# One layer: self-attention, cross-attention over 1500 keys, and routed expert network

A Trainium2 kernel in raw Bass, and a series of changes to it. Each change is traced through the code, then its result is given.

The kernel runs three stages in turn: self-attention over pairs of batch rows, cross-attention of 32 rows against 1500 context positions, and a routed expert network. Each stage opens its own buffers and semaphores in an `ExitStack` and gives each engine it uses one program. In cross-attention, period `n` scores row `n` and starts its value products, finishes row `n - 1`, prepares the score maxima and values of row `m = n + 1`, and projects and rotates the keys of row `k = n + 2`, spread over twelve `kt` slots. The tensor engine does the products, the scalar engine the exponentials and copies, the vector engine the maxima and sine products, gpsimd the cosine products, key sums and query stacks, and the sync engine moves `kh` and `kl` into `kst`. Counting semaphores and two-slot buffers order all of this; a wait whose threshold is a Python integer of zero or less is left out.

## The inputs

The reference program's inputs, by name, type and shape:

~~~text
x: float32 [32, 56, 128]
ctx_1024: float32 [32, 1500, 128]
L0_attn_Wq: float32 [128, 128]
L0_attn_Wk: float32 [128, 128]
L0_attn_Wv: float32 [128, 128]
L0_attn_Wo: float32 [128, 128]
L0_xattn_wq: float32 [128, 128]
L0_xattn_bq: float32 [128]
L0_xattn_wk: float32 [128, 128]
L0_xattn_bk: float32 [128]
L0_xattn_wv: float32 [128, 128]
L0_xattn_bv: float32 [128]
L0_xattn_wo: float32 [128, 128]
L0_xattn_bo: float32 [128]
L0_ffn_w_router: float32 [8, 128]
L0_ffn_w_gate: float32 [256, 128]
L0_ffn_w_down: float32 [8, 128, 256]
~~~

## The kernel

This version passes the check below. Parts that the changes do not touch are left out, as marked.

~~~python
from contextlib import ExitStack
import concourse.bass as bass
from concourse import mybir
F32 = mybir.dt.float32
F32R = mybir.dt.float32r
U32 = mybir.dt.uint32
ALU = mybir.AluOpType
ACT = mybir.ActivationFunctionType
AX = mybir.AxisListType
B, T, D, H, S = 32, 56, 128, 16, 1500
DH = D // H
NT = B // 2
HALF = 64
HT = H * T
KT, NK = 125, 12
NE, FH = 8, 256
CAPACITY = -(-B * T * 5 // (NE * 4))
KC, NKC = 500, 3
NG = HT // 128
HG = 4
VW = DH + 1
EPS = 1e-5
PACK = [("ident", 128), ("causal", T), ("mask_nat", H), ("mask_split", H), ("mask_stack", HG), ("mask_m", NG),
# ... lines 24 to 26 left out
PACK_AT = {}
PACK_N = 0
# ... lines 29 to 31 left out
def wait(eng, sem, value):
    if isinstance(value, int) and value <= 0:
        return
    eng.wait_ge(sem, value)
def mid(ap, n):
    return ap.unsqueeze(1).broadcast_to([ap.shape[0], n, ap.shape[1]])
def last(ap, n):
    return ap.unsqueeze(len(ap.shape)).broadcast_to([*ap.shape, n])
def layer_norm(nc, dve, x, work, stats, s, base):
    n = [base]
    def step(ins):
        n[0] += 1
        ins.then_inc(s["ln"], 1)
        dve.wait_ge(s["ln"], n[0])
    step(nc.vector.tensor_reduce(stats[:, 0, :], x, AX.X, ALU.add))
    step(nc.vector.tensor_scalar(stats[:, 1, :], stats[:, 0, :], -1.0 / D, None, ALU.mult))
    step(nc.vector.tensor_tensor(work, x, last(stats[:, 1, :], D), ALU.add))
    return n, step
def build_self_attention(nc, x_dram, pack, xres, qh, q3, fresh):
    with ExitStack() as ctx:
        sb = lambda name, shape, dt=F32: ctx.enter_context(nc.sbuf_tensor(name, shape, dt))
        sem = lambda name: ctx.enter_context(nc.semaphore("a_" + name))
        bank = [ctx.enter_context(nc.psum_tensor(f"a_bank{i}", [128, 512], F32)) for i in range(8)]
        w = lambda name: pack[:, PACK_AT[name][0]:PACK_AT[name][1]]
        ident = w("ident")
        xc = sb("a_xc", [128, NT, D])
        sq = sb("a_sq", [128, NT, D])
        stats = sb("a_stats", [128, 6, NT])
        ytile = sb("a_ytile", [128, 2, D])
        yT = sb("a_yT", [128, 2, 128])
        prj = sb("a_prj", [128, 2, 256])
        vblk = sb("a_vblk", [128, 2, 2, H // 2, 2, DH])
        kblk = sb("a_kblk", [128, 2, 2, H, T])
        att = sb("a_att", [128, 2, H, HALF])
        small = sb("a_small", [128, 4, H])
        pT = sb("a_pT", [128, H // 2, 128])
        on = sb("a_on", [128, D])
        oT = sb("a_oT", [128, 128])
        y2T = sb("a_y2T", [128, NT, 128])
        qa = sb("a_qa", [128, B, T])
        qb = sb("a_qb", [128, B, T])
        ql = sb("a_ql", [128, B, T])
        names = ("x_in pads ln var_ready std_ready rstd ytile_ready yT_mm yT_copied prj_mm prj_copied kblk_ready s_mm "
                 "masked max_ready shifted exp_done pT_mm pT_copied pv_mm den_ready inv_ready on_ready oT_mm oT_copied "
# ... lines 76 to 79 left out
        def periods(eng, period):
            for p in range(-2, 2):
                period(p, p % 2)
            with eng.Fori(1, NT // 2 - 1) as it:
                for u in range(2):
                    period(2 * it + u, u)
            for p in range(NT - 2, NT):
                period(p, p % 2)
        def has(p):
            return not isinstance(p, int) or 0 <= p < NT
        @block.sync
        def _(sp):
            xv = x_dram.rearrange("(i two) t d -> two t i d", two=2)
            sp.wait_ge(s["pads"], 1)
            sp.dma_start(xres[0:T, :, :], xv[0]).then_inc(s["x_in"], 16)
            sp.dma_start(xres[HALF:HALF + T, :, :], xv[1]).then_inc(s["x_in"], 16)
            sp.wait_ge(s["q_high"], 1)
            for half in range(2):
                for g in range(4):
                    src = slice(64 * half + 16 * g, 64 * half + 16 * g + 16)
                    for quad in range(2):
                        dst = slice(32 * quad + 16 * half, 32 * quad + 16 * half + 16)
                        sp.dma_start(q3[dst, g, :, :], qh[src, :, :]).then_inc(s["q3_in"], 16)
            sp.wait_ge(s["q_low"], 1)
            for half in range(2):
                for g in range(4):
                    src = slice(64 * half + 16 * g, 64 * half + 16 * g + 16)
                    dst = slice(64 + 16 * half, 80 + 16 * half)
                    sp.dma_start(q3[dst, g, :, :], ql[src, :, :]).then_inc(s["q3_in"], 16)
            sp.wait_ge(s["q3_in"], 16 * 24)
        @block.gpsimd
        def _(pool):
            pool.wait_ge(s["pack_in"], 16)
            def period(p, u):
                q, b = p + 2, u % 2
                if has(q):
                    pool.wait_ge(s["prj_copied"], 3 * q + 1)
                    wait(pool, s["s_mm"], q - 1)
                    for a in range(2):
                        kT = prj[:, u, 128 + HALF * a:128 + HALF * a + T]
                        nc.gpsimd.tensor_tensor(kblk[:, b, a, :, :], mid(kT, H), last(w("mask_nat"), T),
                                                ALU.mult).then_inc(s["kblk_ready"], 1)
            periods(pool, period)
        @block.scalar
        def _(act):
            act.wait_ge(s["var_ready"], 1)
            nc.scalar.activation(stats[:, 3, :], stats[:, 2, :], ACT.Sqrt).then_inc(s["std_ready"], 1)
            def period(p, u):
                q, r = p + 2, p + 1
                if has(p):
                    act.wait_ge(s["pT_mm"], p + 1)
                    wait(act, s["pv_mm"], p)
                    for c in range(2):
                        ins = nc.scalar.activation(pT[:, 4 * c:4 * c + 4, :].rearrange("p h t -> p (h t)"),
                                                   bank[4 + c][:, :], ACT.Copy)
                    ins.then_inc(s["pT_copied"], 1)
                if has(q):
                    act.wait_ge(s["yT_mm"], q + 1)
                    wait(act, s["prj_mm"], q - 1)
                    nc.scalar.activation(yT[:, u % 2, :], bank[0][:, 0:128], ACT.Copy).then_inc(s["yT_copied"], 1)
                    act.wait_ge(s["prj_mm"], q + 1)
                    nc.scalar.activation(prj[:, u, :], bank[1][:, 0:256], ACT.Copy).then_inc(s["prj_copied"], 1)
                if has(r):
                    act.wait_ge(s["shifted"], r + 1)
                    a = att[:, (u + 1) % 2, :, 0:T]
                    nc.scalar.activation(a, a, ACT.Exp, scale=float(DH) ** -0.5).then_inc(s["exp_done"], 1)
                if has(p):
                    act.wait_ge(s["oT_mm"], p + 1)
                    wait(act, s["out_mm"], p)
                    nc.scalar.activation(oT[:, :], bank[6][:, 128:256], ACT.Copy).then_inc(s["oT_copied"], 1)
                if has(q):
                    wait(act, s["pv_mm"], q - 1)
                    for odd in range(2):
                        rows = slice(HALF * odd, HALF * odd + T)
                        nc.scalar.activation(
                            vblk[rows, u, :, :, odd, :].rearrange("p a j d -> p (a j) d"),
                            bank[1][rows, 256:512].rearrange("p (aj two d) -> p aj two d", two=2, d=DH)[:, :, odd, :],
                            ACT.Copy).then_inc(s["prj_copied"], 1)
            periods(act, period)
            act.wait_ge(s["var_ready"], 2)
            nc.scalar.activation(stats[:, 3, :], stats[:, 2, :], ACT.Sqrt).then_inc(s["std_ready"], 1)
            for c in range(4):
                act.wait_ge(s["y2T_mm"], c + 1)
                nc.scalar.activation(y2T[:, 4 * c:4 * c + 4, :].rearrange("p i t -> p (i t)"), bank[c][:, :],
                                     ACT.Copy).then_inc(s["y2T_copied"], 1)
            for c in range(4):
                act.wait_ge(s["q_mm"], c + 1)
                nc.scalar.activation(qa[:, 8 * c:8 * c + 8, :],
                                     bank[4 + c][:, :].rearrange("p (b t) -> p b t", t=HALF)[:, :, 0:T],
                                     ACT.Identity, bias=w("bq")).then_inc(s["q_biased"], 1)
            act.wait_ge(s["q_sum"], 1)
            nc.scalar.activation(qh[:, :, :].bitcast(F32R), qb[:, :, :], ACT.Copy).then_inc(s["q_high"], 1)
        @block.tensor
        def _(pe):
            pe.wait_ge(s["pack_in"], 16)
            def period(p, u):
                q, r, b = p + 2, p + 1, u % 2
                if has(p):
                    pe.wait_ge(s["exp_done"], p + 1)
                if has(p):
                    wait(pe, s["pT_copied"], p)
                    for h in range(H // 2):
                        ins = nc.tensor.transpose(bank[4 + h // 4][:, 128 * (h % 4):128 * (h % 4) + 128],
                                                  att[:, b, 2 * h:2 * h + 2, :].rearrange("p h t -> p (h t)"), ident)
                    ins.then_inc(s["pT_mm"], 1)
                if has(q):
                    pe.wait_ge(s["ytile_ready"], q + 1)
                    wait(pe, s["yT_copied"], q)
                    nc.tensor.transpose(bank[0][:, 0:128], ytile[:, b, :], ident).then_inc(s["yT_mm"], 1)
                if has(r):
                    pe.wait_ge(s["kblk_ready"], 2 * (r + 1))
                    wait(pe, s["masked"], r)
                    for hh in range(2):
                        for a in range(2):
                            ins = nc.tensor.matmul(
                                bank[2 + hh][HALF * a:HALF * a + T, 0:HT // 2],
                                prj[:, 1 - u, HALF * a:HALF * a + T],
                                kblk[:, (u + 1) % 2, a, 8 * hh:8 * hh + 8, :].rearrange("p h t -> p (h t)"),
                                start=True, stop=True)
                    ins.then_inc(s["s_mm"], 1)
                if has(q):
                    pe.wait_ge(s["yT_copied"], q + 1)
                    wait(pe, s["prj_copied"], 3 * q)
                    nc.tensor.matmul(bank[1][:, 0:128], w("Wq"), yT[:, b, :], start=True, stop=True)
                    nc.tensor.matmul(bank[1][:, 128:256], w("Wk"), yT[:, b, :], start=True, stop=True)
                    for a in range(2):
                        for half in (0, HALF):
                            ins = nc.tensor.matmul(bank[1][half:half + T, 256 + 128 * a:384 + 128 * a],
                                                   yT[:, b, HALF * a:HALF * a + T], w("Wv"), start=True, stop=True)
                    ins.then_inc(s["prj_mm"], 1)
                if has(p):
                    pe.wait_ge(s["pT_copied"], p + 1)
                    pe.wait_ge(s["prj_copied"], 3 * (p + 1))
                    wait(pe, s["oT_copied"], p)
                    for a in range(2):
                        for j in range(H // 2):
                            ins = nc.tensor.matmul(bank[6][HALF * a:HALF * a + T, 2 * DH * j:2 * DH * (j + 1)],
                                                   pT[:, j, HALF * a:HALF * a + T],
                                                   vblk[:, u, a, j, :, :].rearrange("p o d -> p (o d)"),
                                                   start=True, stop=True)
                    ins.then_inc(s["pv_mm"], 1)
                    pe.wait_ge(s["on_ready"], p + 1)
                    nc.tensor.transpose(bank[6][:, 128:256], on[:, :], ident).then_inc(s["oT_mm"], 1)
                    pe.wait_ge(s["oT_copied"], p + 1)
                    wait(pe, s["x_added"], p)
                    nc.tensor.matmul(bank[7][:, 0:128], oT[:, :], w("Wo"), start=True, stop=True)\
                        .then_inc(s["out_mm"], 1)
# ... lines 227 to 233 left out
            for c in range(4):
                pe.wait_ge(s["y2T_copied"], c + 1)
                nc.tensor.matmul(bank[4 + c][:, :], w("xwq"),
                                 y2T[:, 4 * c:4 * c + 4, :].rearrange("p i t -> p (i t)"),
                                 start=True, stop=True).then_inc(s["q_mm"], 1)
        @block.vector
        def _(dve):
# ... lines 241 to 259 left out
            def period(p, u):
                q, r, b = p + 2, p + 1, u % 2
                if has(q):
                    wait(dve, s["yT_mm"], q - 1)
                    at = bass.ds(q, 1) if not isinstance(q, int) else slice(q, q + 1)
                    nc.vector.tensor_tensor(ytile[:, b, :].unsqueeze(1), xc[:, at, :],
                                            last(stats[:, 5, at], D), ALU.mult).then_inc(s["ytile_ready"], 1)
                if has(p):
                    dve.wait_ge(s["exp_done"], p + 1)
                    nc.vector.tensor_reduce(small[:, 2, :], att[:, b, :, 0:T], AX.X, ALU.add).then_inc(s["den_ready"], 1)
                    dve.wait_ge(s["den_ready"], p + 1)
                    nc.vector.reciprocal(small[:, 3, :], small[:, 2, :]).then_inc(s["inv_ready"], 1)
                if has(r):
                    dve.wait_ge(s["s_mm"], r + 1)
                    wait(dve, s["pT_mm"], r - 1)
                    a = att[:, (u + 1) % 2, :, 0:T]
                    for hh in range(2):
                        ins = nc.vector.tensor_tensor(
                            a[:, 8 * hh:8 * hh + 8, :], bank[2 + hh][:, 0:HT // 2].rearrange("p (h t) -> p h t", t=T),
                            mid(w("causal"), 8), ALU.add)
                    ins.then_inc(s["masked"], 1)
                    dve.wait_ge(s["masked"], r + 1)
                    nc.vector.tensor_reduce(small[:, 0, :], a, AX.X, ALU.max).then_inc(s["max_ready"], 1)
                    dve.wait_ge(s["max_ready"], r + 1)
                    nc.vector.tensor_tensor(a, a, last(small[:, 0, :], T), ALU.subtract).then_inc(s["shifted"], 1)
                if has(p):
                    dve.wait_ge(s["pv_mm"], p + 1)
                    dve.wait_ge(s["inv_ready"], p + 1)
                    wait(dve, s["oT_mm"], p)
                    nc.vector.tensor_tensor(on[:, :].rearrange("p (h d) -> p h d", d=DH),
                                            bank[6][:, 0:128].rearrange("p (h d) -> p h d", d=DH),
                                            last(small[:, 3, :], DH), ALU.mult).then_inc(s["on_ready"], 1)
                    dve.wait_ge(s["out_mm"], p + 1)
                    at = bass.ds(p, 1) if not isinstance(p, int) else slice(p, p + 1)
                    nc.vector.tensor_tensor(xres[:, at, :], xres[:, at, :], bank[7][:, 0:128].unsqueeze(1),
                                            ALU.add).then_inc(s["x_added"], 1)
            periods(dve, period)
            dve.wait_ge(s["x_added"], NT)
# ... lines 298 to 305 left out
            dve.wait_ge(s["q_rot"], 1)
            nc.vector.tensor_tensor(qb[:, :, :], qb[:, :, :], ql[:, :, :], ALU.add).then_inc(s["q_sum"], 1)
            dve.wait_ge(s["q_high"], 1)
            nc.vector.tensor_tensor(ql[:, :, :], qb[:, :, :], qh[:, :, :], ALU.subtract).then_inc(s["q_low"], 1)
def build_cross_attention(nc, ctxT, rot, pack, qh, q3, oall):
    with ExitStack() as ctx:
        sb = lambda name, shape, dt=F32: ctx.enter_context(nc.sbuf_tensor(name, shape, dt))
        sem = lambda name: ctx.enter_context(nc.semaphore("b_" + name))
        psum = lambda name, shape: ctx.enter_context(nc.psum_tensor("b_" + name, shape, F32))
# ... lines 315 to 343 left out
        KDMA = 16 * 24
        NS, NM = 2 * NK, NG * NKC
        block = ctx.enter_context(nc.Block())
        def periods(eng, period):
            for n in range(-2, 2):
                period(n, n % 2, n // 2)
            with eng.Fori(1, B // 2 - 1) as it:
                for u in range(2):
                    period(2 * it + u, u, it)
            for n in range(B - 2, B + 1):
                period(n, n % 2, n // 2)
        def has(n):
            return not isinstance(n, int) or 0 <= n < B
        def row(n):
            return bass.ds(n, 1) if not isinstance(n, int) else slice(n, n + 1)
        @block.sync
        def _(sp):
            sp.dma_start(cx[:, 0, :], ctxT[0]).then_inc(ctx_in[0], 16)
            sp.dma_start(cx[:, 1, :], ctxT[1]).then_inc(ctx_in[1], 16)
            sp.dma_start(cosk[:, :], rot[0]).then_inc(s["rot_in"], 16)
            sp.dma_start(sink[:, :], rot[1]).then_inc(s["rot_in"], 16)
            def period(n, u, it):
                m, o = n + 1, 1 - u
                if has(n + 3):
                    nxt = ctxT[n + 3] if isinstance(n, int) else \
                        ctxT[bass.ds(sp.snap(n + 3), 1)].rearrange("o p s -> (o p) s")
                made, used = m + 1, 3 * (m + 1)
                if not isinstance(n, int):
                    made, used = sp.snap(made), sp.snap(used)
                if has(m):
                    sp.wait_ge(s["kh_done"], made)
                    for part_, dsts in (("h", (0, 64)), ("l", (32,))):
                        if part_ == "l":
                            sp.wait_ge(s["kl_done"], made)
                        src = kh[:, o, :] if part_ == "h" else kl
                        for half in range(2):
                            for g in range(4):
                                at = slice(64 * half + 16 * g, 64 * half + 16 * g + 16)
                                for d in dsts:
                                    sp.dma_start(kst[d + 16 * half:d + 16 * half + 16, o, g, :].bitcast(F32),
                                                 src[at, :].bitcast(F32)).then_inc(kst_in[o], 16)
                if has(n + 3) and (not isinstance(n, int) or n >= -1):
                    sp.wait_ge(s["v_mm"], used)
                    sp.wait_ge(s["k_mm"], used)
                    sp.dma_start(cx[:, o, :], nxt).then_inc(ctx_in[o], 16)
            for n in range(-2, 2):
                period(n, n % 2, n // 2)
            with sp.Fori(1, B // 2 - 2) as it:
                for u in range(2):
                    period(2 * it + u, u, it)
            for n in range(B - 4, B):
                period(n, n % 2, n // 2)
        @block.gpsimd
        def _(pool):
            nc.gpsimd.memset(kst[96:128, :, :, :].bitcast(F32), 1.0).then_inc(s["ones_ready"], 1)
            pool.wait_ge(s["ones_ready"], 2)
            pool.wait_ge(s["rot_in"], 32)
            def block_queries(n, b):
                wait(pool, s["maxs_mm"], NM * (n - 1))
                nc.gpsimd.tensor_tensor(qblk[:, b, :].rearrange("p (h t) -> p h t", t=T),
                                        qh[:, row(n), :].broadcast_to([128, H, T]),
                                        last(w("mask_split"), T), ALU.mult).then_inc(s["qblk_ready"], 1)
            def period(n, u, it):
                m, k, o = n + 1, n + 2, 1 - u
                if has(m):
                    wait(pool, s["s_mm"], NS * (m - 1))
                    for g in range(4):
                        nc.gpsimd.tensor_tensor(
                            qst[0:96, o, HG * T * g:HG * T * (g + 1)].rearrange("p (h t) -> p h t", t=T),
                            q3[:, g, row(m), :].broadcast_to([96, HG, T]),
                            last(w("mask_stack")[0:96], T), ALU.mult).then_inc(s["qst_ready"], 1)
                if has(k):
                    wait(pool, s["kl_done"], k)
                    wait(pool, s["kh_done"], k)
                    for q in range(NKC):
                        at = slice(KC * q, KC * (q + 1))
                        pool.wait_ge(s["k_copied"], NKC * k + q + 1)
                        nc.gpsimd.tensor_tensor(kr[:, at], kb[:, at], cosk[:, at], ALU.mult)\
                            .then_inc(s["cos_done"], 1)
                    pool.wait_ge(s["cos_done"], NKC * (k + 1))
                    pool.wait_ge(s["sin_done"], NKC * (k + 1))
                    nc.gpsimd.tensor_tensor(kr[:, :], kr[:, :], ks[:, :], ALU.add).then_inc(s["k_sum"], 1)
                    block_queries(k, u)
                    pool.wait_ge(s["kh_done"], k + 1)
                    wait(pool, kst_in[1 - u], KDMA * (it + u + 1))
                    nc.gpsimd.tensor_tensor(kl[:, :], kr[:, :], kh[:, u, :].bitcast(F32), ALU.subtract)\
                        .then_inc(s["kl_done"], 1)
            periods(pool, period)
        V_SLOT = {0: 0, 2: 1, 4: 2}
        K_SLOT = {1: 0, 3: 1, 5: 2}
        M_COUNT = [3, 3, 2, 3, 2, 3, 1, 2, 2]
        M_SLOT = [range(sum(M_COUNT[:i]), sum(M_COUNT[:i + 1])) for i in range(len(M_COUNT))]
        SIN_SLOT = {2: 0, 4: 1, 6: 2}
        ROW_SLOT = 9
        @block.scalar
        def _(act):
            def period(n, u, it):
                m, k, o = n + 1, n + 2, 1 - u
                for kt in range(NK):
                    if has(n):
                        wait(act, s["pv_mm"], NK * n + kt - 2)
                        for hh in range(2):
                            c = NS * n + 2 * kt + hh
                            act.wait_ge(s["s_mm"], c + 1)
                            nc.scalar.activation(prob[:, kt % 3, HT // 2 * hh:HT // 2 * (hh + 1)],
                                                 exp_bank[0:KT, (2 * kt + hh) % 3, 0:HT // 2],
                                                 ACT.Exp).then_inc(s["exp_done"], 1)
                    if kt == 1 and has(n - 1):
                        act.wait_ge(s["pv_mm"], NK * n)
                        wait(act, s["oT_mm"], n - 1)
                        nc.scalar.activation(osb[:, :, :, 0:T].rearrange("p j a t -> p (j a) t"),
                                             o_bank[:, :, :].rearrange("p j (a t) -> p (j a) t", t=T), ACT.Copy).then_inc(s["o_copied"], 1)
                    if kt in V_SLOT and has(m):
                        q = V_SLOT[kt]
                        act.wait_ge(s["v_mm"], 3 * m + q + 1)
                        wait(act, s["pv_mm"], NK * n)
                        if q == 0 and isinstance(n, int) and n <= 0:
                            act.wait_ge(s["ones_ready"], 2)
                        nc.scalar.activation(
                            v[:, o, 4 * q:4 * q + 4, :, 0:DH].rearrange("p k h d -> p (k h) d"),
                            v_bank[0:KT, :].rearrange("p (kh d) -> p kh d", d=DH), ACT.Copy).then_inc(s["v_copied"], 1)
                    if kt in K_SLOT and has(k):
                        q = K_SLOT[kt]
                        act.wait_ge(s["k_mm"], 3 * k + q + 1)
                        wait(act, s["cos_done"], NKC * (k - 1) + q + 1)
                        wait(act, s["sin_done"], NKC * (k - 1) + q + 1)
                        nc.scalar.activation(kb[:, KC * q:KC * (q + 1)], k_bank[:, 0:KC], ACT.Identity,
                                             bias=w("bk")).then_inc(s["k_copied"], 1)
                if has(k):
                    act.wait_ge(s["k_sum"], k + 1)
                    wait(act, s["maxs_mm"], NM * (k - 1))
                    wait(act, kst_in[u], KDMA * (it + 1))
                    nc.scalar.activation(kh[:, u, :], kr[:, :], ACT.Copy).then_inc(s["kh_done"], 1)
            periods(act, period)
        @block.tensor
        def _(pe):
            pe.wait_ge(s["ones_ready"], 2)
            def products(n, u, kt):
                pe.wait_ge(s["exp_done"], NS * n + 2 * kt + 2)
                if kt == 0:
                    pe.wait_ge(s["v_copied"], 3 * (n + 1))
                    wait(pe, s["o_copied"], n)
                for j in range(H // 2):
                    ins = nc.tensor.matmul(
                        o_bank[32 * (j % 4):32 * (j % 4) + 2 * VW, j // 4, 0:2 * T],
                        v[:, u, kt, 2 * j:2 * j + 2, :].rearrange("p h d -> p (h d)"),
                        prob[:, kt % 3, 2 * T * j:2 * T * (j + 1)],
                        start=(kt == 0 and j < 4), stop=(kt == NK - 1), skip_group_check=True)
                ins.then_inc(s["pv_mm"], 1)
            def period(n, u, it):
                m, k, o = n + 1, n + 2, 1 - u
                def maxima(c):
                    g, q = divmod(c, NKC)
                    if c == 0:
                        pe.wait_ge(s["kh_done"], m + 1)
                        pe.wait_ge(s["qblk_ready"], m + 1)
                    wait(pe, s["chunk_max"], NM * m + c - 1)
                    nc.tensor.matmul(max_bank[:, (o + c) % 2, 0:KC], qblk[:, o, 128 * g:128 * g + 128],
                                     kh[:, o, KC * q:KC * (q + 1)], start=True, stop=True)\
                        .then_inc(s["maxs_mm"], 1)
                for kt in range(NK):
                    chunks = list(M_SLOT[kt]) if kt < len(M_SLOT) and has(m) else []
                    if has(n):
                        if kt == 0:
                            pe.wait_ge(s["qst_ready"], 4 * (n + 1))
                            pe.wait_ge(s["row_ready"], n + 1)
                            pe.wait_ge(kst_in[u], KDMA * (it + 1))
                        for hh in range(2):
                            wait(pe, s["exp_done"], NS * n + 2 * kt + hh - 2)
                            for g in range(2 * hh, 2 * hh + 2):
                                ins = nc.tensor.matmul(
                                    exp_bank[0:KT, (2 * kt + hh) % 3, HG * T * (g % 2):HG * T * (g % 2 + 1)],
                                    kst[:, u, g, KT * kt:KT * (kt + 1)], qst[:, u, HG * T * g:HG * T * (g + 1)],
                                    start=True, stop=True)
                            ins.then_inc(s["s_mm"], 1)
                            if chunks:
                                maxima(chunks.pop(0))
                        if kt > 0:
                            products(n, u, kt - 1)
                    if kt == 0 and has(n - 1):
                        products(n - 1, o, NK - 1)
                    for c in chunks:
                        maxima(c)
                    if kt in V_SLOT and has(m):
                        q = V_SLOT[kt]
                        if q == 0:
                            pe.wait_ge(ctx_in[o], 16 * ((it + u) + 1))
                            wait(pe, s["row_ready"], m)
                        wait(pe, s["v_copied"], 3 * m + q)
                        for j in range(4):
                            ins = nc.tensor.matmul(v_bank[0:KT, 128 * j:128 * j + 128],
                                                   cx[:, o, KT * (4 * q + j):KT * (4 * q + j + 1)], w("xwv"),
                                                   start=True, stop=True)
                        ins.then_inc(s["v_mm"], 1)
                    if kt in K_SLOT and has(k):
                        q = K_SLOT[kt]
                        if q == 0:
                            pe.wait_ge(ctx_in[u], 16 * (it + 2))
                            wait(pe, s["o_ready"], n - 1)
                        wait(pe, s["k_copied"], 3 * k + q)
                        nc.tensor.matmul(k_bank[:, 0:KC], w("xwk"), cx[:, u, KC * q:KC * (q + 1)],
                                         start=True, stop=True).then_inc(s["k_mm"], 1)
                    if kt == 6 and has(n - 1):
                        pe.wait_ge(s["o_copied"], n)
                        wait(pe, s["k_copied"], min_rows(n))
                        wait(pe, s["o_ready"], n - 1)
                        for j in range(2):
                            ins = nc.tensor.transpose(k_bank[:, 128 * j:128 * j + 128],
                                                      osb[:, j, :, :].rearrange("p a t -> p (a t)"), ident)
                        ins.then_inc(s["oT_mm"], 1)
                    if kt == ROW_SLOT and has(m):
                        pe.wait_ge(s["max_ready"], m + 1)
                        pe.wait_ge(s["v_copied"], 3 * (m + 1))
                        nc.tensor.transpose(v_bank[0:NG, 0:128], mx[:, :], ident).then_inc(s["mT_mm"], 1)
            def min_rows(n):
                return min(3 * (n + 3), 3 * B) if isinstance(n, int) else 3 * (n + 3)
            periods(pe, period)
        @block.vector
        def _(dve):
            nc.vector.memset(v[:, :, :, :, DH:VW], 1.0)
            nc.vector.memset(qst[96:128, :, :].bitcast(F32), 0.0)
            nc.vector.memset(osb[:, :, :, :], 0.0)
            nc.vector.memset(o_bank[:, :, :], 0.0).then_inc(s["ones_ready"], 1)
            dve.wait_ge(s["rot_in"], 32)
            lo, hi = slice(0, 64), slice(64, 128)
            def period(n, u, it):
                m, k, o = n + 1, n + 2, 1 - u
                for kt in range(NK):
                    if kt < len(M_SLOT) and has(m):
                        if kt == 0:
                            wait(dve, s["max_ready"], m)
                        for c in M_SLOT[kt]:
                            dve.wait_ge(s["maxs_mm"], NM * m + c + 1)
                            nc.vector.tensor_reduce(part[:, c // NKC, c % NKC:c % NKC + 1],
                                                    max_bank[:, (o + c) % 2, 0:KC], AX.X, ALU.max)\
                                .then_inc(s["chunk_max"], 1)
                    if kt == ROW_SLOT and has(m):
                        dve.wait_ge(s["chunk_max"], NM * (m + 1))
                        wait(dve, s["mT_mm"], m)
                        nc.vector.tensor_reduce(mx[:, :], part[:, :, :], AX.X, ALU.max, negate=True)\
                            .then_inc(s["max_ready"], 1)
                        dve.wait_ge(s["mT_mm"], m + 1)
                        dve.wait_ge(s["ones_ready"], 2)
                        wait(dve, s["s_mm"], NS * (m - 1))
                        nc.vector.tensor_tensor(qst[96:96 + NG, o, :].rearrange("p (g r) -> p g r", r=128),
                                                mid(v_bank[0:NG, 0:128], NG), last(w("mask_m")[0:NG], 128),
                                                ALU.mult).then_inc(s["row_ready"], 1)
                    if kt in SIN_SLOT and has(k):
                        q = SIN_SLOT[kt]
                        at = slice(KC * q, KC * (q + 1))
                        dve.wait_ge(s["k_copied"], NKC * k + q + 1)
                        wait(dve, s["k_sum"], k)
                        nc.vector.tensor_tensor(ks[lo, at], kb[hi, at], sink[hi, at], ALU.mult)
                        nc.vector.tensor_tensor(ks[hi, at], kb[lo, at], sink[lo, at], ALU.mult)\
                            .then_inc(s["sin_done"], 1)
                    if kt == 7 and has(n - 1):
                        dve.wait_ge(s["oT_mm"], n)
                        for a in range(2):
                            ov = k_bank[HALF * a:HALF * a + T, 0:256].rearrange("p (j q r) -> p j q r", j=2, r=32)
                            nc.vector.reciprocal(inv[HALF * a:HALF * a + T, :, :, :],
                                                 ov[:, :, :, VW * a + DH:VW * a + VW]).then_inc(s["inv_ready"], 1)
                        dve.wait_ge(s["inv_ready"], 2 * n)
                        dst = oall[HALF * o:HALF * o + T, row_tile(n - 1, it, u), :]\
                            .rearrange("p i (j q a d) -> p (i j) q a d", j=2, a=2, d=DH)
                        for a in range(2):
                            ov = k_bank[HALF * a:HALF * a + T, 0:256].rearrange("p (j q r) -> p j q r", j=2, r=32)
                            ins = nc.vector.tensor_tensor(dst[:, :, :, a, :], ov[:, :, :, VW * a:VW * a + DH],
                                                          inv[HALF * a:HALF * a + T, :, :, :]
                                                          .broadcast_to([T, 2, 4, DH]), ALU.mult)
                        ins.then_inc(s["o_ready"], 1)
            def row_tile(n, it, u):
                t = it if u == 1 else it - 1
                return bass.ds(t, 1) if not isinstance(t, int) else slice(t, t + 1)
            periods(dve, period)
def build_experts(nc, pack, wd_dram, xres, oall, out_dram):
    with ExitStack() as ctx:
        sb = lambda name, shape, dt=F32: ctx.enter_context(nc.sbuf_tensor(name, shape, dt))
        sem = lambda name: ctx.enter_context(nc.semaphore("c_" + name))
        bank = [ctx.enter_context(nc.psum_tensor(f"c_bank{i}", [128, 512], F32)) for i in range(8)]
# ... lines 623 to 649 left out
        def _(pe):
            pe.wait_ge(s["ready"], 2)
            nc.tensor.matmul(bank[7][0:1, 0:D], w("bv"), w("xwo"), start=True, stop=True).then_inc(s["brow_mm"], 1)
            for c in range(4):
                for j in range(4):
# ... lines 655 to 678 left out
            nc.tensor.matmul(bank[0][:, 0:NT * NE], w("tri"), hots, start=True, stop=True)
            nc.tensor.matmul(bank[1][:, 0:NT * NE], ones[:, :], hots, start=True, stop=True).then_inc(s["cum_mm"], 1)
            def tile(i, u):
                wait(pe, s["h_done"], 2 * i)
                at = bass.ds(i, 1) if not isinstance(i, int) else slice(i, i + 1)
                for f in range(2):
                    nc.tensor.matmul(bank[6 + f][:, 0:128], w("wg")[:, 128 * f:128 * f + 128],
                                     yT[:, at, :].rearrange("p i t -> p (i t)"), start=True, stop=True)\
                        .then_inc(s["h_mm"], 1)
# ... lines 688 to 708 left out
        def _(act):
            for c in range(4):
                act.wait_ge(s["oT_mm"], c + 1)
                nc.scalar.activation(oT[:, 4 * c:4 * c + 4, :].rearrange("p i t -> p (i t)"), bank[c][:, :],
                                     ACT.Copy).then_inc(s["oT_copied"], 1)
            act.wait_ge(s["var_ready"], 1)
            nc.scalar.activation(stats[:, 3, :], stats[:, 2, :], ACT.Sqrt).then_inc(s["std_ready"], 1)
            for c in range(4):
                act.wait_ge(s["yT_mm"], c + 1)
                nc.scalar.activation(yT[:, 4 * c:4 * c + 4, :].rearrange("p i t -> p (i t)"), bank[c][:, :],
                                     ACT.Copy).then_inc(s["yT_copied"], 1)
            act.wait_ge(s["gap_ready"], 1)
            nc.scalar.activation(ex[:, :, :], ex[:, :, :], ACT.Exp).then_inc(s["ex_ready"], 1)
            nc.scalar.activation(g[:, 1, :], g[:, 0, :], ACT.Exp).then_inc(s["exp2_done"], 1)
            def tile(i, u):
                for f in range(2):
                    act.wait_ge(s["h_mm"], 2 * i + f + 1)
                    if f == 0:
                        wait(act, s["e_mm"], i - 1)
                    nc.scalar.activation(hid[:, u, f, :], bank[6 + f][:, 0:128], ACT.Silu).then_inc(s["h_done"], 1)
            tile(0, 0)
            tile(1, 1)
            with act.Fori(1, NT // 2) as it:
                for u in range(2):
                    tile(2 * it + u, u)
        @block.vector
        def _(dve):
            nc.vector.memset(ones[:, :], 1.0).then_inc(s["ready"], 1)
            nc.vector.memset(acc[:, :, :], 0.0).then_inc(s["ready"], 1)
            dve.wait_ge(s["brow_mm"], 1)
            nc.vector.tensor_tensor(brow[0:1, :], bank[7][0:1, 0:D], w("bo")[0:1, :], ALU.add).then_inc(s["brow_ready"], 1)
            for c in range(4):
                dve.wait_ge(s["o_mm"], c + 1)
                nc.vector.tensor_tensor(xres[:, 4 * c:4 * c + 4, :], xres[:, 4 * c:4 * c + 4, :],
                                        bank[4 + c % 3][:, :].rearrange("p (i d) -> p i d", d=D),
                                        ALU.add).then_inc(s["x_added"], 1)
            dve.wait_ge(s["x_added"], 4)
            n, step = layer_norm(nc, dve, xres[:, :, :], xc[:, :, :], stats, s, 0)
# ... lines 747 to 801 left out
            step(nc.vector.tensor_tensor(sq[:, :, 0:NE], hot[:, 1, :, :], last(g[:, 7, :], NE), ALU.mult))
            nc.vector.tensor_tensor(comb[:, :, :], comb[:, :, :], sq[:, :, 0:NE], ALU.add).then_inc(s["comb_ready"], 1)
            dve.wait_ge(s["comb_ready"], 1)
            def tile(i, u):
# ... lines 806 to 823 left out
        def _(sp):
            sp.dma_start(wd[:, :, :], wd_dram).then_inc(s["wd_in"], 16)
            ov = out_dram.rearrange("(i two) t d -> two t i d", two=2)
            for c in range(4):
                sp.wait_ge(s["e_done"], 4 * (c + 1))
                at = slice(4 * c, 4 * c + 4)
                sp.dma_start(ov[0][:, at, :], acc[0:T, at, :]).then_inc(s["out_in"], 16)
                sp.dma_start(ov[1][:, at, :], acc[HALF:HALF + T, at, :]).then_inc(s["out_in"], 16)
            sp.wait_ge(s["out_in"], 16 * 8)
def build(nc, x, ctxT, rot, packed, wd, out):
    with ExitStack() as ctx:
        sb = lambda name, shape, dt=F32: ctx.enter_context(nc.sbuf_tensor(name, shape, dt))
# ... lines 836 to 839 left out
        fresh = {"pack_in": ctx.enter_context(nc.semaphore("pack_in"))}
# ... lines 841 to 844 left out
            def _(sp):
                sp.dma_start(pack[:, :], packed).then_inc(fresh["pack_in"], 16)
            @block.vector
            def _(dve):
                nc.vector.memset(oall[:, :, :], 0.0)
# ... lines 850 to 852 left out
def kernel(x, ctx_1024, L0_attn_Wq, L0_attn_Wk, L0_attn_Wv, L0_attn_Wo, L0_xattn_wq, L0_xattn_bq, L0_xattn_wk,
# ... lines 854 to 859 left out
    def tables(length, inverse, factor):
# ... lines 861 to 871 left out
        return np.tile(cos, (2 * H, 1)), np.concatenate([np.tile(sin, (H, 1)), -np.tile(sin, (H, 1))])
# ... lines 873 to 908 left out
    args = [nc.dram_tensor(k, v.shape, mybir.dt.from_np(v.dtype), kind="ExternalInput").ap()
            for k, v in arrays.items()]
    out = nc.dram_tensor("out", (B, T, D), F32, kind="ExternalOutput").ap()
# ... lines 912 to 915 left out
~~~

## The check

Each version is built for the chip and then run in the instruction-level simulator with its race detector on. The run must end, and the outputs must be finite and agree with the reference within bounds. A version can fail by a data race (a PSUM bank conflict among them), a semaphore race, a deadlock, NaN or inf, wrong values, a read of memory that it has not written, or a refusal by the build. The simulator fills memory that was never written with NaN and refuses most reads of bytes that still belong to an earlier tile.

## Change 1, to the kernel above

~~~diff
--- before.py
+++ after.py
@@ -522,8 +522,8 @@
                             products(n, u, kt - 1)
                     if kt == 0 and has(n - 1):
                         products(n - 1, o, NK - 1)
-                    for c in chunks:
-                        maxima(c)
+                    if kt == 1 and has(n - 1):
+                        pass
                     if kt in V_SLOT and has(m):
                         q = V_SLOT[kt]
                         if q == 0:
@@ -551,7 +551,17 @@
                             ins = nc.tensor.transpose(k_bank[:, 128 * j:128 * j + 128],
                                                       osb[:, j, :, :].rearrange("p a t -> p (a t)"), ident)
                         ins.then_inc(s["oT_mm"], 1)
-                    if kt == ROW_SLOT and has(m):
+                    if kt < len(M_SLOT) and has(m):
+                        if kt == 0:
+                            pe.wait_ge(s["kh_done"], m + 1)
+                            pe.wait_ge(s["qblk_ready"], m + 1)
+                        for c in M_SLOT[kt]:
+                            g, q = divmod(c, NKC)
+                            wait(pe, s["chunk_max"], NM * m + c - 1)
+                            nc.tensor.matmul(max_bank[:, (o + c) % 2, 0:KC], qblk[:, o, 128 * g:128 * g + 128],
+                                             kh[:, o, KC * q:KC * (q + 1)], start=True, stop=True)\
+                                .then_inc(s["maxs_mm"], 1)
+                    if kt == NK - 1 and has(m):
                         pe.wait_ge(s["max_ready"], m + 1)
                         pe.wait_ge(s["v_copied"], 3 * (m + 1))
                         nc.tensor.transpose(v_bank[0:NG, 0:128], mx[:, :], ident).then_inc(s["mT_mm"], 1)
~~~

The change moves the tensor engine's `max_bank` matmuls from the leftover-`chunks` loop to an inline loop late in each `kt` step, and moves the `mx` transpose from `ROW_SLOT` to `kt == NK - 1`. Two things are to be checked: whether the vector engine's `mT_mm` wait at `ROW_SLOT` can still be met, and whether each chunk is issued once per period, so that `maxs_mm` matches its waiters' counts.

At `ROW_SLOT` the vector engine issues the `mx` reduction, which raises `max_ready`, before it waits for `mT_mm`. The transpose at `kt == NK - 1` needs that `max_ready` and `v_copied` at `3 * (m + 1)`, whose last copy comes at `kt` 4. Otherwise slots 9 to 11 of the tensor engine wait only for `exp_done`, and the vector engine's other work of the period lies before slot 9. The wait can be met.

The `hh` loop still runs `maxima(chunks.pop(0))`, up to two chunks a slot, and the new loop runs all of `M_SLOT[kt]`. In period 0, with `m` = 1 and `o` = 1, slot 0 issues chunks 0, 1, 0, 1, 2. The first chunk 0 raises `maxs_mm` to 22 and releases the reduction of `max_bank[:, 1, 0:KC]`. The repeat writes that bank after waiting for `chunk_max` at 20, and chunk 1 between them asks only for 21, all supplied by period -1.

Read and write are unordered and may overlap, which the Trainium skill's PSUM page calls a collision. Chunk 2's wait for 24 is also met by the repeated chunk 0, but the race comes first.

Verdict: it fails with a data race.

Result: the version failed with a data race.

~~~text
PsumBankConflict: PSUM bank conflict (core 0): DVE READ(b_max_bank) and the earlier PE WRITE(b_max_bank) both use PSUM bank 1, partitions 0-31, and nothing orders them: the earlier instruction is PE instruction #663 and engine DVE is only synchronized with PE instructions through #655. Two engines may not access one 2048-byte PSUM bank within the same 32-partition quadrant at the same time, reads included and whether or not their bytes overlap (here partitions 0-127 on PE and 0-127 on DVE): the bank is one single-ported RAM per partition and the hardware does not arbitrate. On trn2 the NEFF runs to completion and NRT reports TRAINIUM_NC_ERROR_TYPE_PSUM_COLLISION (NRT_EXEC_COMPLETED_WITH_ERR, code 1004), a colliding read can return corrupted data and a colliding Activation or DVE write is mostly dropped; measured for every pairing of a PE write, an Activation read or write and a DVE read or write in one block, clean across quadrants and across banks. Order the two with a semaphore wait, or put them on different banks. (neuron-cc's scheduler fences such pairs, in a pass concourse does not run; Tile serializes the accesses to each PSUM bank.)
[cut]
~~~

## Change 2, to the kernel above

~~~diff
--- before.py
+++ after.py
@@ -367,7 +367,7 @@
                 if has(n + 3):
                     nxt = ctxT[n + 3] if isinstance(n, int) else \
                         ctxT[bass.ds(sp.snap(n + 3), 1)].rearrange("o p s -> (o p) s")
-                made, used = m + 1, 3 * (m + 1)
+                made, used = 4 * (m + 1), 3 * (m + 1)
                 if not isinstance(n, int):
                     made, used = sp.snap(made), sp.snap(used)
                 if has(m):
@@ -420,11 +420,11 @@
                         pool.wait_ge(s["k_copied"], NKC * k + q + 1)
                         nc.gpsimd.tensor_tensor(kr[:, at], kb[:, at], cosk[:, at], ALU.mult)\
                             .then_inc(s["cos_done"], 1)
-                    pool.wait_ge(s["cos_done"], NKC * (k + 1))
-                    pool.wait_ge(s["sin_done"], NKC * (k + 1))
-                    nc.gpsimd.tensor_tensor(kr[:, :], kr[:, :], ks[:, :], ALU.add).then_inc(s["k_sum"], 1)
+                        pool.wait_ge(s["cos_done"], NKC * k + q + 1)
+                        pool.wait_ge(s["sin_done"], NKC * k + q + 1)
+                        nc.gpsimd.tensor_tensor(kr[:, at], kr[:, at], ks[:, at], ALU.add).then_inc(s["k_sum"], 1)
                     block_queries(k, u)
-                    pool.wait_ge(s["kh_done"], k + 1)
+                    pool.wait_ge(s["kh_done"], NKC * (k + 1))
                     wait(pool, kst_in[1 - u], KDMA * (it + u + 1))
                     nc.gpsimd.tensor_tensor(kl[:, :], kr[:, :], kh[:, u, :].bitcast(F32), ALU.subtract)\
                         .then_inc(s["kl_done"], 1)
@@ -434,6 +434,7 @@
         M_COUNT = [3, 3, 2, 3, 2, 3, 1, 2, 2]
         M_SLOT = [range(sum(M_COUNT[:i]), sum(M_COUNT[:i + 1])) for i in range(len(M_COUNT))]
         SIN_SLOT = {2: 0, 4: 1, 6: 2}
+        HIGH_SLOT = {4: 0, 6: 1, 8: 2}
         ROW_SLOT = 9
         @block.scalar
         def _(act):
@@ -469,11 +470,13 @@
                         wait(act, s["sin_done"], NKC * (k - 1) + q + 1)
                         nc.scalar.activation(kb[:, KC * q:KC * (q + 1)], k_bank[:, 0:KC], ACT.Identity,
                                              bias=w("bk")).then_inc(s["k_copied"], 1)
-                if has(k):
-                    act.wait_ge(s["k_sum"], k + 1)
-                    wait(act, s["maxs_mm"], NM * (k - 1))
-                    wait(act, kst_in[u], KDMA * (it + 1))
-                    nc.scalar.activation(kh[:, u, :], kr[:, :], ACT.Copy).then_inc(s["kh_done"], 1)
+                    if kt in HIGH_SLOT and has(k):
+                        q = HIGH_SLOT[kt]
+                        act.wait_ge(s["k_sum"], NKC * k + q + 1)
+                        wait(act, s["maxs_mm"], NM * (k - 1))
+                        wait(act, kst_in[u], KDMA * (it + 1))
+                        nc.scalar.activation(kh[:, u, KC * q:KC * (q + 1)], kr[:, KC * q:KC * (q + 1)],
+                                             ACT.Copy).then_inc(s["kh_done"], 1)
             periods(act, period)
         @block.tensor
         def _(pe):
@@ -493,9 +496,9 @@
             def period(n, u, it):
                 m, k, o = n + 1, n + 2, 1 - u
                 def maxima(c):
-                    g, q = divmod(c, NKC)
+                    q, g = divmod(c, NG)
                     if c == 0:
-                        pe.wait_ge(s["kh_done"], m + 1)
+                        pe.wait_ge(s["kh_done"], NKC * (m + 1))
                         pe.wait_ge(s["qblk_ready"], m + 1)
                     wait(pe, s["chunk_max"], NM * m + c - 1)
                     nc.tensor.matmul(max_bank[:, (o + c) % 2, 0:KC], qblk[:, o, 128 * g:128 * g + 128],
@@ -574,7 +577,7 @@
                             wait(dve, s["max_ready"], m)
                         for c in M_SLOT[kt]:
                             dve.wait_ge(s["maxs_mm"], NM * m + c + 1)
-                            nc.vector.tensor_reduce(part[:, c // NKC, c % NKC:c % NKC + 1],
+                            nc.vector.tensor_reduce(part[:, c % NG, c // NG:c // NG + 1],
                                                     max_bank[:, (o + c) % 2, 0:KC], AX.X, ALU.max)\
                                 .then_inc(s["chunk_max"], 1)
                     if kt == ROW_SLOT and has(m):
@@ -592,7 +595,7 @@
                         q = SIN_SLOT[kt]
                         at = slice(KC * q, KC * (q + 1))
                         dve.wait_ge(s["k_copied"], NKC * k + q + 1)
-                        wait(dve, s["k_sum"], k)
+                        wait(dve, s["k_sum"], NKC * (k - 1) + q + 1)
                         nc.vector.tensor_tensor(ks[lo, at], kb[hi, at], sink[hi, at], ALU.mult)
                         nc.vector.tensor_tensor(ks[hi, at], kb[lo, at], sink[lo, at], ALU.mult)\
                             .then_inc(s["sin_done"], 1)
~~~

The change splits the `k_sum` add and the `kh` copy into thirds, places the copies at `HIGH_SLOT`, reorders the maxima by key third, and rescales several semaphore thresholds. Two things are to be checked: whether the scalar engine's `k_sum` waits at `HIGH_SLOT` close no cycle of waits among the engines, and whether `kh_done` and `kl_done` both reach the value `made` that the sync engine awaits.

Thirds enter `kb` at `kt` 1, 3 and 5, and the vector engine forms their sine products at 2, 4 and 6. Gpsimd adds third `q` once `cos_done` and `sin_done` reach `NKC * k + q + 1`, so the `HIGH_SLOT` waits at 4, 6 and 8 depend on copies issued three slots earlier. The maxima reduced before those products need exponentials only through slots 1, 3 and 4. No circle closes here.

`kh_done` rises three per key block and `kl_done` one. In period -1, with `m` = 0, `made` is 4. Block 1's first third brings `kh_done` to 4, and the sync engine sends 16 "h" transfers, 256 on `kst_in[0]`. It then waits for `kl_done` at 4, which block 0 has left at 1.

Block 1's subtraction, gpsimd's next increment of `kl_done`, waits for `kst_in[0]` at `KDMA` = 384. The missing 128 are the eight "l" transfers behind the sync engine's wait, so each engine awaits the other. The final `made`, 128, also exceeds the totals 96 and 32, but the circle at `m` = 0 comes first.

Verdict: it deadlocks.

Result: the version deadlocked.

~~~text
DeadlockException: Deadlock detected!
simulate(): machine quiescent with 24 timeline(s) still parked — deadlock:
  core 0 I-1189: parked on SemWait { wait: SyncWait { sync_type: semaphore, id: 141, ant_name: Some("b_kst_in0"), wait_mode: sem_ge_imm, wait_value: Some(384), wait_reg: None }, receive_overhead_ns: 35 }
  core 0 I-1190: parked on DeviceAcquire { device: Engine { engine: Pool, component: WAIT_STAGE }, role: OTHER, parts: DeviceParts { mask: 65535, mode: 0 } }
  core 0 I-1191: parked on DeviceAcquire { device: Engine { engine: Pool, component: WAIT_STAGE }, role: OTHER, parts: DeviceParts { mask: 65535, mode: 0 } }
  core 0 I-1192: parked on DeviceAcquire { device: Engine { engine: Pool, component: WAIT_STAGE }, role: OTHER, parts: DeviceParts { mask: 65535, mode: 0 } }
[cut]
~~~

## Change 3, to the kernel above

~~~diff
--- before.py
+++ after.py
@@ -367,14 +367,12 @@
                 if has(n + 3):
                     nxt = ctxT[n + 3] if isinstance(n, int) else \
                         ctxT[bass.ds(sp.snap(n + 3), 1)].rearrange("o p s -> (o p) s")
-                made, used = m + 1, 3 * (m + 1)
+                made, used = 4 * (m + 1), 3 * (m + 1)
                 if not isinstance(n, int):
                     made, used = sp.snap(made), sp.snap(used)
                 if has(m):
-                    sp.wait_ge(s["kh_done"], made)
+                    sp.wait_ge(s["qst_ready"], made)
                     for part_, dsts in (("h", (0, 64)), ("l", (32,))):
-                        if part_ == "l":
-                            sp.wait_ge(s["kl_done"], made)
                         src = kh[:, o, :] if part_ == "h" else kl
                         for half in range(2):
                             for g in range(4):
@@ -414,7 +412,7 @@
                             last(w("mask_stack")[0:96], T), ALU.mult).then_inc(s["qst_ready"], 1)
                 if has(k):
                     wait(pool, s["kl_done"], k)
-                    wait(pool, s["kh_done"], k)
+                    wait(pool, s["kh_done"], NKC * k)
                     for q in range(NKC):
                         at = slice(KC * q, KC * (q + 1))
                         pool.wait_ge(s["k_copied"], NKC * k + q + 1)
@@ -434,6 +432,7 @@
         M_COUNT = [3, 3, 2, 3, 2, 3, 1, 2, 2]
         M_SLOT = [range(sum(M_COUNT[:i]), sum(M_COUNT[:i + 1])) for i in range(len(M_COUNT))]
         SIN_SLOT = {2: 0, 4: 1, 6: 2}
+        HIGH_SLOT = {4: 0, 6: 1, 8: 2}
         ROW_SLOT = 9
         @block.scalar
         def _(act):
@@ -469,11 +468,13 @@
                         wait(act, s["sin_done"], NKC * (k - 1) + q + 1)
                         nc.scalar.activation(kb[:, KC * q:KC * (q + 1)], k_bank[:, 0:KC], ACT.Identity,
                                              bias=w("bk")).then_inc(s["k_copied"], 1)
-                if has(k):
-                    act.wait_ge(s["k_sum"], k + 1)
-                    wait(act, s["maxs_mm"], NM * (k - 1))
-                    wait(act, kst_in[u], KDMA * (it + 1))
-                    nc.scalar.activation(kh[:, u, :], kr[:, :], ACT.Copy).then_inc(s["kh_done"], 1)
+                    if kt in HIGH_SLOT and has(k):
+                        q = HIGH_SLOT[kt]
+                        act.wait_ge(s["k_sum"], NKC * k + q + 1)
+                        wait(act, s["maxs_mm"], NM * (k - 1))
+                        wait(act, kst_in[u], KDMA * (it + 1))
+                        nc.scalar.activation(kh[:, u, KC * q:KC * (q + 1)], kr[:, KC * q:KC * (q + 1)],
+                                             ACT.Copy).then_inc(s["kh_done"], 1)
             periods(act, period)
         @block.tensor
         def _(pe):
@@ -493,9 +494,9 @@
             def period(n, u, it):
                 m, k, o = n + 1, n + 2, 1 - u
                 def maxima(c):
-                    g, q = divmod(c, NKC)
+                    q, g = divmod(c, NG)
                     if c == 0:
-                        pe.wait_ge(s["kh_done"], m + 1)
+                        pe.wait_ge(s["kh_done"], NKC * (m + 1))
                         pe.wait_ge(s["qblk_ready"], m + 1)
                     wait(pe, s["chunk_max"], NM * m + c - 1)
                     nc.tensor.matmul(max_bank[:, (o + c) % 2, 0:KC], qblk[:, o, 128 * g:128 * g + 128],
@@ -574,7 +575,7 @@
                             wait(dve, s["max_ready"], m)
                         for c in M_SLOT[kt]:
                             dve.wait_ge(s["maxs_mm"], NM * m + c + 1)
-                            nc.vector.tensor_reduce(part[:, c // NKC, c % NKC:c % NKC + 1],
+                            nc.vector.tensor_reduce(part[:, c % NG, c // NG:c // NG + 1],
                                                     max_bank[:, (o + c) % 2, 0:KC], AX.X, ALU.max)\
                                 .then_inc(s["chunk_max"], 1)
                     if kt == ROW_SLOT and has(m):
@@ -592,7 +593,7 @@
                         q = SIN_SLOT[kt]
                         at = slice(KC * q, KC * (q + 1))
                         dve.wait_ge(s["k_copied"], NKC * k + q + 1)
-                        wait(dve, s["k_sum"], k)
+                        wait(dve, s["k_sum"], NKC * (k - 1) + q + 1)
                         nc.vector.tensor_tensor(ks[lo, at], kb[hi, at], sink[hi, at], ALU.mult)
                         nc.vector.tensor_tensor(ks[hi, at], kb[lo, at], sink[lo, at], ALU.mult)\
                             .then_inc(s["sin_done"], 1)
~~~

The change copies `kh` in thirds at `HIGH_SLOT`, reorders the maxima by key third, rescales several thresholds, and gates the `kst` transfers on `qst_ready` alone. Two things are to be checked: whether gpsimd's `kh_done` wait before the `kl` subtraction covers all thirds of `kh`, and whether gpsimd's increments of `k_sum` reach the thresholds that the scalar and vector engines await.

`kh_done` rises by three per key block, one increment for each third at `HIGH_SLOT`. Gpsimd's line before the subtraction is still `pool.wait_ge(s["kh_done"], k + 1)`. For `k` = 0 that is 1, which covers 500 of 1500 columns; for `k` = 1 it is 2, already passed by block 0's three copies. The subtraction reads all of `kh[:, u, :]`, so the wait leaves a race. It is never reached, because of the second place.

Gpsimd increments `k_sum` once per block, after `k_copied`, `cos_done` and `sin_done` have covered all three thirds. In period -2, with `k` = 0, the scalar engine copies third 0 at `kt` 1 and third 1 at `kt` 3, so `k_copied` stands at 2. At `kt` 4 it waits for `k_sum` at 1. Third 2 is copied at `kt` 5, behind that wait.

Gpsimd's loop at `q` = 2 waits for `k_copied` at 3, as does the vector engine at `kt` 6. The scalar engine awaits gpsimd's sum, and gpsimd awaits the scalar engine's copy. The tensor engine stops in period -1 at `kh_done` 3.

Verdict: it deadlocks.

Result: the version deadlocked.

~~~text
DeadlockException: Deadlock detected!
simulate(): machine quiescent with 20 timeline(s) still parked — deadlock:
  core 0 I-1144: parked on SemWait { wait: SyncWait { sync_type: semaphore, id: 145, ant_name: Some("b_k_copied"), wait_mode: sem_ge_imm, wait_value: Some(3), wait_reg: None }, receive_overhead_ns: 35 }
  core 0 I-1146: parked on DeviceAcquire { device: Engine { engine: Pool, component: WAIT_STAGE }, role: OTHER, parts: DeviceParts { mask: 65535, mode: 0 } }
  core 0 I-1372: parked on SemWait { wait: SyncWait { sync_type: semaphore, id: 150, ant_name: Some("b_k_sum"), wait_mode: sem_ge_imm, wait_value: Some(1), wait_reg: None }, receive_overhead_ns: 8 }
  core 0 I-1374: parked on DeviceAcquire { device: Engine { engine: Activation, component: WAIT_STAGE }, role: OTHER, parts: DeviceParts { mask: 65535, mode: 0 } }
[cut]
~~~

## Change 4, to the kernel above

~~~diff
--- before.py
+++ after.py
@@ -367,14 +367,12 @@
                 if has(n + 3):
                     nxt = ctxT[n + 3] if isinstance(n, int) else \
                         ctxT[bass.ds(sp.snap(n + 3), 1)].rearrange("o p s -> (o p) s")
-                made, used = m + 1, 3 * (m + 1)
+                made, used = 4 * (m + 1), 3 * (m + 1)
                 if not isinstance(n, int):
                     made, used = sp.snap(made), sp.snap(used)
                 if has(m):
-                    sp.wait_ge(s["kh_done"], made)
+                    sp.wait_ge(s["qst_ready"], made)
                     for part_, dsts in (("h", (0, 64)), ("l", (32,))):
-                        if part_ == "l":
-                            sp.wait_ge(s["kl_done"], made)
                         src = kh[:, o, :] if part_ == "h" else kl
                         for half in range(2):
                             for g in range(4):
@@ -414,17 +412,17 @@
                             last(w("mask_stack")[0:96], T), ALU.mult).then_inc(s["qst_ready"], 1)
                 if has(k):
                     wait(pool, s["kl_done"], k)
-                    wait(pool, s["kh_done"], k)
+                    wait(pool, s["kh_done"], NKC * k)
                     for q in range(NKC):
                         at = slice(KC * q, KC * (q + 1))
                         pool.wait_ge(s["k_copied"], NKC * k + q + 1)
                         nc.gpsimd.tensor_tensor(kr[:, at], kb[:, at], cosk[:, at], ALU.mult)\
                             .then_inc(s["cos_done"], 1)
-                    pool.wait_ge(s["cos_done"], NKC * (k + 1))
-                    pool.wait_ge(s["sin_done"], NKC * (k + 1))
-                    nc.gpsimd.tensor_tensor(kr[:, :], kr[:, :], ks[:, :], ALU.add).then_inc(s["k_sum"], 1)
+                        pool.wait_ge(s["cos_done"], NKC * k + q + 1)
+                        pool.wait_ge(s["sin_done"], NKC * k + q + 1)
+                        nc.gpsimd.tensor_tensor(kr[:, at], kr[:, at], ks[:, at], ALU.add).then_inc(s["k_sum"], 1)
                     block_queries(k, u)
-                    pool.wait_ge(s["kh_done"], k + 1)
+                    pool.wait_ge(s["kh_done"], NKC * (k + 1))
                     wait(pool, kst_in[1 - u], KDMA * (it + u + 1))
                     nc.gpsimd.tensor_tensor(kl[:, :], kr[:, :], kh[:, u, :].bitcast(F32), ALU.subtract)\
                         .then_inc(s["kl_done"], 1)
@@ -434,6 +432,7 @@
         M_COUNT = [3, 3, 2, 3, 2, 3, 1, 2, 2]
         M_SLOT = [range(sum(M_COUNT[:i]), sum(M_COUNT[:i + 1])) for i in range(len(M_COUNT))]
         SIN_SLOT = {2: 0, 4: 1, 6: 2}
+        HIGH_SLOT = {4: 0, 6: 1, 8: 2}
         ROW_SLOT = 9
         @block.scalar
         def _(act):
@@ -469,11 +468,13 @@
                         wait(act, s["sin_done"], NKC * (k - 1) + q + 1)
                         nc.scalar.activation(kb[:, KC * q:KC * (q + 1)], k_bank[:, 0:KC], ACT.Identity,
                                              bias=w("bk")).then_inc(s["k_copied"], 1)
-                if has(k):
-                    act.wait_ge(s["k_sum"], k + 1)
-                    wait(act, s["maxs_mm"], NM * (k - 1))
-                    wait(act, kst_in[u], KDMA * (it + 1))
-                    nc.scalar.activation(kh[:, u, :], kr[:, :], ACT.Copy).then_inc(s["kh_done"], 1)
+                    if kt in HIGH_SLOT and has(k):
+                        q = HIGH_SLOT[kt]
+                        act.wait_ge(s["k_sum"], NKC * k + q + 1)
+                        wait(act, s["maxs_mm"], NM * (k - 1))
+                        wait(act, kst_in[u], KDMA * (it + 1))
+                        nc.scalar.activation(kh[:, u, KC * q:KC * (q + 1)], kr[:, KC * q:KC * (q + 1)],
+                                             ACT.Copy).then_inc(s["kh_done"], 1)
             periods(act, period)
         @block.tensor
         def _(pe):
@@ -493,9 +494,9 @@
             def period(n, u, it):
                 m, k, o = n + 1, n + 2, 1 - u
                 def maxima(c):
-                    g, q = divmod(c, NKC)
+                    q, g = divmod(c, NG)
                     if c == 0:
-                        pe.wait_ge(s["kh_done"], m + 1)
+                        pe.wait_ge(s["kh_done"], NKC * (m + 1))
                         pe.wait_ge(s["qblk_ready"], m + 1)
                     wait(pe, s["chunk_max"], NM * m + c - 1)
                     nc.tensor.matmul(max_bank[:, (o + c) % 2, 0:KC], qblk[:, o, 128 * g:128 * g + 128],
@@ -574,7 +575,7 @@
                             wait(dve, s["max_ready"], m)
                         for c in M_SLOT[kt]:
                             dve.wait_ge(s["maxs_mm"], NM * m + c + 1)
-                            nc.vector.tensor_reduce(part[:, c // NKC, c % NKC:c % NKC + 1],
+                            nc.vector.tensor_reduce(part[:, c % NG, c // NG:c // NG + 1],
                                                     max_bank[:, (o + c) % 2, 0:KC], AX.X, ALU.max)\
                                 .then_inc(s["chunk_max"], 1)
                     if kt == ROW_SLOT and has(m):
@@ -592,7 +593,7 @@
                         q = SIN_SLOT[kt]
                         at = slice(KC * q, KC * (q + 1))
                         dve.wait_ge(s["k_copied"], NKC * k + q + 1)
-                        wait(dve, s["k_sum"], k)
+                        wait(dve, s["k_sum"], NKC * (k - 1) + q + 1)
                         nc.vector.tensor_tensor(ks[lo, at], kb[hi, at], sink[hi, at], ALU.mult)
                         nc.vector.tensor_tensor(ks[hi, at], kb[lo, at], sink[lo, at], ALU.mult)\
                             .then_inc(s["sin_done"], 1)
~~~

The change splits the `k_sum` add and the `kh` copy into thirds, reorders the maxima by key third, and gates the `kst` transfers on `qst_ready` instead of `kh_done` and `kl_done`. Two things are to be checked: whether `qst_ready` at `made` implies that `kh` and `kl` for that `m` are complete, and whether the `k_sum` waits at `HIGH_SLOT` close no cycle of waits.

In the period before it stacks `qst` for `m`, gpsimd has `k` equal to that `m`: it waits for `kh_done` at `NKC * (k + 1)`, all three thirds, and subtracts into `kl`. Four `qst` products follow and bring `qst_ready` to `4 * (m + 1)`, which is `made`. By the Trainium skill's GPSIMD page each core finishes its share before starting the next instruction, and completion needs all eight cores, so `qst_ready` at `made` implies both `kh` and `kl`. Those products also waited for `s_mm` at `NS * (m - 1)`, so the last readers of `kst[:, o]` are done. The following `kl` write waits for `kst_in[1 - u]`, fed by transfers that this earlier `qst_ready` already released.

Thirds are copied at `kt` 1, 3, 5, multiplied at 2, 4, 6, and awaited in `k_sum` at 4, 6, 8; gpsimd raises `k_sum` to `NKC * k + q + 1` per third. Before its products the vector engine reduces maxima through slots 2, 4, 6, for which the tensor engine needs `exp_done` up to 24n + 3, + 7, + 10, reached by exponentials of slots 1, 3, 4. All precede the scalar engine's waits, so no circle closes.

Verdict: it passes the check.

Result: the version passed the check.
